# A change to a kernel

A Trainium2 kernel in raw Bass. Each change is traced through the code before it is run; then its result is given, and at the end why.

## The inputs

From the reference program:

~~~python
kernel_name = 'mk_cond_seq_d1_seqx_r4_389f8b'
_drawn_inputs = setup_inputs
def setup_inputs(seed: int=0):
    np.random.seed(seed)
    _w = jnp.asarray
    def _rec_inputs():
        import jax
        import jax.numpy as jnp
        _rk = jax.random.key(seed)
        x = -0.0003929 + 0.9999 * jax.random.normal(jax.random.fold_in(_rk, 1), (32, 256, 256), jnp.float32)
        _lenS = 256 - jax.random.randint(jax.random.fold_in(_rk, 7), (32,), 0, max(1, 256 // 4) + 1, jnp.int32)
        _lenS2 = 256 - jax.random.randint(jax.random.fold_in(_rk, 8), (32,), 0, max(1, 256 // 4) + 1, jnp.int32)
        cond_256 = -0.0209273 + 1.04763 * jax.random.normal(jax.random.fold_in(_rk, 11), (32, 64), jnp.float32)
        return (x, cond_256)
    x, cond_256 = _rec_inputs()
    def _L0_cond_setup():
        import jax, jax.numpy as jnp
        import numpy as np
        EPS = 1e-06
        def act_quant(x):
            scale = 127.0 / jnp.clip(jnp.max(jnp.abs(x), axis=-1, keepdims=True), 1e-05, None)
            return jnp.clip(jnp.round(x * scale), -128.0, 127.0) / scale
        def weight_quant(w):
            scale = 1.0 / jnp.clip(jnp.mean(jnp.abs(w)), 1e-05, None)
            return jnp.clip(jnp.round(w * scale), -1.0, 1.0) / scale
        key = jax.random.key(seed)
        k0, k1, k2, k3, k4 = jax.random.split(key, 5)
        B, S, D, FF, C = (4, 1024, 256, 1024, 64)
        return {'x': jax.random.normal(k0, (B, S, D), jnp.float32), 'cond': jax.random.normal(k1, (B, C), jnp.float32), 'norm_w': jax.random.normal(k2, (D, C), jnp.float32) * 0.02, 'up_w': jax.random.normal(k3, (2 * FF, D), jnp.float32) * 0.02, 'down_w': jax.random.normal(k4, (D, FF), jnp.float32) * 0.02}
    _L0_cond_all = _L0_cond_setup()
    _L0_cond_in = {k: v for k, v in _L0_cond_all.items() if k in ('norm_w', 'up_w', 'down_w')}
    del _L0_cond_all
    return {'x': x, 'cond_256': cond_256, 'L0_cond_norm_w': _L0_cond_in['norm_w'], 'L0_cond_up_w': _L0_cond_in['up_w'], 'L0_cond_down_w': _L0_cond_in['down_w']}
def setup_inputs(seed=0):
    import zlib
    import numpy as np
    out = dict(_drawn_inputs(seed))
    spreads = {}
    factors = {'cond_256': 8.0, 'L0_cond_norm_w': 8.0}
    for name, (base, spread) in spreads.items():
        noise = np.random.default_rng([zlib.crc32(name.encode()), seed]).standard_normal(out[name].shape)
        drawn = base * np.exp(spread * noise) if base else spread * noise
        out[name] = jnp.asarray(drawn.astype(out[name].dtype))
    for name, factor in factors.items():
        out[name] = (out[name] * factor).astype(out[name].dtype)
    return out
~~~

## The kernel

This version passes the check below.

~~~python
from contextlib import ExitStack
import concourse.bass as bass
from concourse import mybir
P = 128
def build(nc, x, x_t, cond_t, norm_w_t, up_w_t, down_w_t, out):
    fp32, fp32r, bf16, i16 = mybir.dt.float32, mybir.dt.float32r, mybir.dt.bfloat16, mybir.dt.int16
    ALU, ACT, AX = mybir.AluOpType, mybir.ActivationFunctionType, mybir.AxisListType
    B, _, _, D = x.shape
    D = x.shape[3]
    TPB = x.shape[2]
    C = cond_t.shape[0]
    KD = D // P
    NP = up_w_t.shape[0]
    W = up_w_t.shape[4]
    FF = NP * W
    KF = FF // P
    TILES = B * TPB
    UNIT = 4
    UNITS = TILES // UNIT
    RMS_EPS = 1e-6
    CLIP = 1e-5
    ROUND = 1.5 * 2.0 ** 23
    LAG = 3
    ctx = ExitStack()
    with ctx:
        def sb(name, shape, dt):
            return ctx.enter_context(nc.sbuf_tensor(name, shape, dt))
        def ps(name, shape, dt):
            return ctx.enter_context(nc.psum_tensor(name, shape, dt))
        def sem(name):
            return ctx.enter_context(nc.semaphore(name))
        up_raw = sb("up_raw", [P, NP * 2, KD, W], fp32)
        up_hi = sb("up_hi", [P, NP * 2, KD, W], fp32r)
        up_lo = sb("up_lo", [P, NP * 2, KD, W], fp32r)
        down_raw = sb("down_raw", [P, KF, D], fp32)
        down_tmp = sb("down_tmp", [P, KF, D], fp32)
        down_t = sb("down_t", [P, KF, D], bf16)
        cond_sb = sb("cond_sb", [C, B], fp32)
        norm_sb = sb("norm_sb", [C, D], fp32)
        scale_t = sb("scale_t", [P, KD, B], fp32)
        ones = sb("ones", [P, P], fp32)
        minus_half = sb("minus_half", [P, 1], fp32)
        rms_eps = sb("rms_eps", [P, 1], fp32)
        abs_sum = sb("abs_sum", [P, 1], fp32)
        mean_abs = sb("mean_abs", [P, 1], fp32)
        down_scale = sb("down_scale", [P, 1], fp32)
        x_all = sb("x_all", [P, B, TPB, D], fp32)
        xt_in = [sb(f"xt_in{i}", [P, KD, TPB, P], fp32) for i in range(2)]
        scaled = [sb(f"scaled{i}", [P, KD, P], fp32) for i in range(2)]
        a_hi = [sb(f"a_hi{i}", [P, KD, P], fp32r) for i in range(2)]
        a_lo = [sb(f"a_lo{i}", [P, KD, P], fp32r) for i in range(2)]
        squares = [sb(f"squares{i}", [P, D], fp32) for i in range(2)]
        mean_sq = sb("mean_sq", [P, UNIT], fp32)
        mean_sq_eps = sb("mean_sq_eps", [P, UNIT], fp32)
        rstd = sb("rstd", [P, UNIT], fp32)
        gelu = [sb(f"gelu{i}", [P, W], fp32) for i in range(NP)]
        h = [sb(f"h{i}", [P, FF], fp32) for i in range(2)]
        h_max = sb("h_max", [P, UNIT], fp32)
        q_step = sb("q_step", [P, UNIT], fp32)
        q_scale = sb("q_scale", [P, UNIT], fp32)
        y_scale = sb("y_scale", [P, UNIT], fp32)
        q_rounded = [sb(f"q_rounded{i}", [P, FF], fp32) for i in range(2)]
        q = [sb(f"q{i}", [P, FF], bf16) for i in range(2)]
        q_t = [sb(f"q_t{i}", [P, KF, P], bf16) for i in range(UNIT)]
        y_sb = [sb(f"y_sb{i}", [P, TPB, D], fp32) for i in range(2)]
        p_gate = [ps(f"p_gate{i}", [P, W], fp32) for i in range(NP)]
        p_val = [ps(f"p_val{i}", [P, W], fp32) for i in range(NP)]
        p_y = [ps(f"p_y{i}", [P, 512], fp32) for i in range(2)]
        up_in = [sem(f"up_in{i}") for i in range(NP * 2 * KD)]
        down_in = sem("down_in")
        cond_in = sem("cond_in")
        norm_in = sem("norm_in")
        xt_landed = [sem(f"xt_landed{i}") for i in range(2)]
        x_landed = [sem(f"x_landed{i}") for i in range(2)]
        stored = [sem(f"stored{i}") for i in range(2)]
        consts_ready = sem("consts_ready")
        pool_step = sem("pool_step")
        dve_step = sem("dve_step")
        scale_done = sem("scale_done")
        scale_ready = sem("scale_ready")
        up_hi_ready = sem("up_hi_ready")
        up_lo_ready = sem("up_lo_ready")
        abs_ready = sem("abs_ready")
        total_done = sem("total_done")
        ternary_step = sem("ternary_step")
        down_ready = sem("down_ready")
        y_scale_ready = sem("y_scale_ready")
        a_ready = sem("a_ready")
        squares_done = sem("squares_done")
        rstd_ready = sem("rstd_ready")
        gate_done = sem("gate_done")
        val_done = sem("val_done")
        gelu_done = sem("gelu_done")
        h_done = sem("h_done")
        q_rounded_ready = sem("q_rounded_ready")
        q_ready = sem("q_ready")
        qt_landed = [sem(f"qt_landed{i}") for i in range(UNIT)]
        y_done = sem("y_done")
        y_ready = sem("y_ready")
        def units(eng, body, last=None):
            body(0, True)
            with eng.Fori(1, UNITS) as u:
                body(u, False)
        block = ctx.enter_context(nc.Block())
        @block.sync
        def _(sp):
            def load_xt(u, i):
                sp.dma_start(xt_in[i][:, :, :, :], x_t[bass.ds(2 * u + i, 1)]).then_inc(xt_landed[i], 16)
            def load_x(u, i):
                b = 2 * u + i
                sp.dma_start(x_all[:, bass.ds(b, 1), :, :],
                             x[bass.ds(b, 1)].rearrange("b p j d -> p b j d")).then_inc(x_landed[i], 16)
            def store(u, i):
                b = 2 * u + i
                sp.wait_ge(y_ready, UNIT * u + TPB * i + TPB)
                sp.dma_start(out[bass.ds(b, 1)].rearrange("b p j d -> p b j d"),
                             y_sb[i][:, :, :].rearrange("p (b j) d -> p b j d", b=1)).then_inc(stored[i], 16)
            tiles = sp.alloc_register("tiles")
            def transpose(u, j):
                count = UNIT * u + j + 1
                if not isinstance(u, int):
                    sp.reg_mov(tiles, count)
                    count = tiles
                sp.wait_ge(q_ready, 1)
                sp.wait_ge(q_ready, count)
                sp.dma_start_transpose(q_t[j][:, :, :], q[j % 2][:, :]).then_inc(qt_landed[j], 16)
            def load_up(c):
                for k in range(KD):
                    sp.dma_start(up_raw[:, c, k, :], up_w_t[c // 2, c % 2, :, k, :]).then_inc(up_in[c * KD + k], 16)
            load_xt(0, 0)
            load_up(0)
            load_up(1)
            load_x(0, 0)
            load_up(2)
            load_up(3)
            sp.dma_start(down_raw[:, :, :], down_w_t).then_inc(down_in, 16)
            load_xt(0, 1)
            load_x(0, 1)
            def unit(u, first, last):
                for j in range(UNIT):
                    i = j // TPB
                    if j >= 1:
                        transpose(u, j - 1)
                    elif not first:
                        transpose(u - 1, UNIT - 1)
                    if j % TPB == 0 and not first:
                        store(u - 1, i)
                    if j % TPB == TPB - 1 and not last:
                        sp.wait_ge(a_ready, UNIT * u + TPB * (i + 1))
                        sp.wait_ge(squares_done, UNIT * u + TPB * (i + 1))
                        load_xt(u + 1, i)
                        load_x(u + 1, i)
            unit(0, True, False)
            with sp.Fori(1, UNITS - 1) as u:
                unit(u, False, False)
            unit(UNITS - 1, False, True)
            transpose(UNITS - 1, UNIT - 1)
            for i in range(2):
                store(UNITS - 1, i)
            for i in range(2):
                sp.wait_ge(stored[i], 16 * (UNITS + 1))
        @block.gpsimd
        def _(pool):
            pool.memset(ones[:, :], 1.0).then_inc(consts_ready, 1)
            pool.memset(minus_half[:, :], -0.5).then_inc(pool_step, 1)
            pool.memset(rms_eps[:, :], RMS_EPS).then_inc(pool_step, 1)
            pool.wait_ge(pool_step, 2)
            pool.wait_ge(scale_ready, 1)
            BEFORE, PER_TILE = 2, 3
            def tile(u, j, first):
                i, half, s = j // TPB, j % TPB, j % 2
                t = UNIT * u + j
                step = BEFORE + PER_TILE * t
                b = 2 * u + i
                if half == 0:
                    pool.wait_ge(xt_landed[i], 16 * (u + 1))
                if not (first and j < 2):
                    pool.wait_ge(val_done, NP * (t - 1))
                scale = scale_t[:, :, bass.ds(b, 1)].to_broadcast([P, KD, P])
                def mean():
                    pool.wait_ge(squares_done, t + 1)
                    pool.tensor_tensor(mean_sq_eps[:, j:j + 1], mean_sq[:, j:j + 1], rms_eps[:, :],
                                       ALU.add).then_inc(pool_step, 1)
                def product():
                    pool.tensor_tensor(scaled[s][:, :, :], xt_in[i][:, :, half, :], scale,
                                       ALU.mult).then_inc(pool_step, 1)
                    pool.tensor_tensor(a_hi[s][:, :, :], xt_in[i][:, :, half, :], scale,
                                       ALU.mult).then_inc(pool_step, 1)
                def low_part():
                    pool.tensor_tensor(a_lo[s][:, :, :], scaled[s][:, :, :], a_hi[s][:, :, :].bitcast(fp32),
                                       ALU.subtract).then_inc(a_ready, 1)
                if first:
                    product()
                    pool.wait_ge(pool_step, step + 2)
                    low_part()
                    mean()
                    pool.wait_ge(pool_step, step + 3)
                else:
                    mean()
                    product()
                    pool.wait_ge(pool_step, step + 3)
                    low_part()
                pool.tensor_tensor(rstd[:, j:j + 1], mean_sq_eps[:, j:j + 1], minus_half[:, :],
                                   ALU.pow).then_inc(rstd_ready, 1)
            def unit(u, first):
                for j in range(UNIT):
                    tile(u, j, first)
            units(pool, unit)
        @block.scalar
        def _(act):
            def square(u, j, first=False):
                if not (first and j < 2):
                    act.wait_ge(squares_done, UNIT * u + j - 1)
                i = j // TPB
                if j % TPB == 0:
                    act.wait_ge(x_landed[i], 16 * (u + 1))
                b = 2 * u + i
                act.activation(squares[j % 2][:, :], x_all[:, bass.ds(b, 1), j % TPB, :].rearrange("p b d -> p (b d)"), ACT.Square,
                               scale=D ** -0.5, accum_out=mean_sq[:, j:j + 1]).then_inc(squares_done, 1)
            def integers(u, j, first):
                t = UNIT * u + j
                act.wait_ge(q_rounded_ready, t + 1)
                if not (first and j < 2):
                    before = (u, j - 2) if j >= 2 else (u - 1, j - 2 + UNIT)
                    act.wait_ge(qt_landed[before[1]], 16 * (before[0] + 1))
                act.activation(q[j % 2][:, :], q_rounded[j % 2][:, :], ACT.Copy, bias=-ROUND).then_inc(q_ready, 1)
            act.preload_act_table(ACT.Gelu)
            act.dma_start(cond_sb[:, :], cond_t).then_inc(cond_in, 16)
            act.dma_start(norm_sb[:, :], norm_w_t).then_inc(norm_in, 16)
            for c in range(NP * 2):
                for k in range(KD):
                    act.wait_ge(up_in[c * KD + k], 16)
                    act.activation(up_hi[:, c, k, :], up_raw[:, c, k, :], ACT.Copy).then_inc(up_hi_ready, 1)
                if c == 1:
                    square(0, 0, True)
            square(0, 1, True)
            def unit(u, first, last=False):
                for j in range(UNIT):
                    t = UNIT * u + j
                    act.wait_ge(rstd_ready, t + 1)
                    for c in range(NP):
                        act.wait_ge(gate_done, NP * t + c + 1)
                        if not (first and j == 0):
                            act.wait_ge(h_done, NP * (t - 1) + c + 1)
                        act.activation(gelu[c][:, :], p_gate[c][:, :], ACT.Gelu,
                                       scale=rstd[:, j:j + 1]).then_inc(gelu_done, 1)
                        if c == 0 and j >= 1:
                            integers(u, j - 1, first)
                        elif c == 0 and not first:
                            integers(u - 1, UNIT - 1, False)
                    if first and j == 0:
                        act.wait_ge(down_in, 16)
                        act.activation(down_tmp[:, :, :], down_raw[:, :, :], ACT.Abs,
                                       accum_out=abs_sum[:, :]).then_inc(abs_ready, 1)
                    if j + 2 < UNIT:
                        square(u, j + 2)
                    elif not last:
                        square(u + 1, j + 2 - UNIT)
            unit(0, True)
            with act.Fori(1, UNITS - 1) as u:
                unit(u, False)
            unit(UNITS - 1, False, last=True)
            integers(UNITS - 1, UNIT - 1, False)
        @block.vector
        def _(dve):
            for i in range(2):
                dve.sem_inc(stored[i], 16)
            dve.wait_ge(scale_done, 1)
            nc.vector.tensor_scalar(scale_t[:, :, :], p_y[0][:, 0:KD * B].rearrange("p (k b) -> p k b", k=KD),
                                    1.0, None, ALU.add).then_inc(scale_ready, 1)
            for c in range(NP * 2 * KD):
                dve.wait_ge(up_hi_ready, c + 1)
                cols = (slice(None), c // KD, c % KD, slice(None))
                nc.vector.tensor_tensor(up_lo[cols], up_raw[cols], up_hi[cols].bitcast(fp32),
                                        ALU.subtract).then_inc(up_lo_ready, 1)
            def ternary():
                dve.wait_ge(total_done, 1)
                nc.vector.tensor_scalar(mean_abs[:, :], p_y[1][:, 0:1], 1.0 / (FF * D), CLIP,
                                        ALU.mult, ALU.max).then_inc(ternary_step, 1)
                dve.wait_ge(ternary_step, 1)
                nc.vector.reciprocal(down_scale[:, :], mean_abs[:, :]).then_inc(ternary_step, 1)
                dve.wait_ge(ternary_step, 2)
                nc.vector.tensor_scalar(down_tmp[:, :, :], down_raw[:, :, :], down_scale[:, 0:1], ROUND,
                                        ALU.mult, ALU.add).then_inc(ternary_step, 1)
                dve.wait_ge(ternary_step, 3)
                nc.vector.tensor_scalar(down_tmp[:, :, :], down_tmp[:, :, :], ROUND, 1.0,
                                        ALU.subtract, ALU.min).then_inc(ternary_step, 1)
                dve.wait_ge(ternary_step, 4)
                nc.vector.tensor_scalar(down_t[:, :, :], down_tmp[:, :, :], -1.0, None,
                                        ALU.max).then_inc(down_ready, 1)
            PER_TILE = 3
            def finish(u, j):
                i, half = j // TPB, j % TPB
                t = UNIT * u + j
                dve.wait_ge(y_done, t + 1)
                dve.wait_ge(y_scale_ready, t + 1)
                if half == 0:
                    dve.wait_ge(stored[i], 16 * (u + 1))
                nc.vector.scalar_tensor_tensor(y_sb[i][:, half, :], p_y[j % 2][:, 0:D], y_scale[:, j:j + 1],
                                               x_all[:, bass.ds(2 * u + i, 1), half, :].rearrange("p b d -> p (b d)"),
                                               op0=ALU.mult, op1=ALU.add).then_inc(y_ready, 1)
            def unit(u, first):
                for j in range(UNIT):
                    t, s = UNIT * u + j, j % 2
                    step = PER_TILE * t
                    dve.wait_ge(rstd_ready, t + 1)
                    for c in range(NP):
                        dve.wait_ge(val_done, NP * t + c + 1)
                        dve.wait_ge(gelu_done, NP * t + c + 1)
                        nc.vector.scalar_tensor_tensor(h[s][:, c * W:(c + 1) * W], p_val[c][:, :],
                                                       rstd[:, j:j + 1], gelu[c][:, :],
                                                       op0=ALU.mult, op1=ALU.mult).then_inc(h_done, 1)
                        if c == 0:
                            if j >= LAG:
                                finish(u, j - LAG)
                            elif not first:
                                finish(u - 1, j - LAG + UNIT)
                    dve.wait_ge(h_done, NP * (t + 1))
                    nc.vector.tensor_reduce(h_max[:, j:j + 1], h[s][:, :], axis=AX.X, op=ALU.max,
                                            apply_absolute_value=True).then_inc(dve_step, 1)
                    dve.wait_ge(dve_step, step + 1)
                    nc.vector.tensor_scalar(q_step[:, j:j + 1], h_max[:, j:j + 1], CLIP, 1.0 / 127.0,
                                            ALU.max, ALU.mult).then_inc(dve_step, 1)
                    dve.wait_ge(dve_step, step + 2)
                    nc.vector.reciprocal(q_scale[:, j:j + 1], q_step[:, j:j + 1]).then_inc(dve_step, 1)
                    if not (first and j < 2):
                        dve.wait_ge(q_ready, t - 1)
                    dve.wait_ge(dve_step, step + 3)
                    nc.vector.tensor_scalar(q_rounded[s][:, :], h[s][:, :], q_scale[:, j:j + 1], ROUND,
                                            ALU.mult, ALU.add).then_inc(q_rounded_ready, 1)
                    if first and j == 0:
                        ternary()
                    nc.vector.tensor_scalar(y_scale[:, j:j + 1], q_step[:, j:j + 1], mean_abs[:, 0:1], None,
                                            ALU.mult).then_inc(y_scale_ready, 1)
            unit(0, True)
            with dve.Fori(1, UNITS) as u:
                unit(u, False)
            for j in range(UNIT - LAG, UNIT):
                finish(UNITS - 1, j)
        @block.tensor
        def _(pe):
            pe.wait_ge(cond_in, 16)
            pe.wait_ge(norm_in, 16)
            for k in range(KD):
                last = nc.tensor.matmul(p_y[0][:, k * B:(k + 1) * B], norm_sb[:, k * P:(k + 1) * P], cond_sb[:, :],
                                        start=True, stop=True)
            last.then_inc(scale_done, 1)
            def up(u, j, c, first):
                s = j % 2
                t = UNIT * u + j
                if c == 0:
                    pe.wait_ge(a_ready, t + 1)
                for which, bank, done, read in ((0, p_gate[c], gate_done, gelu_done), (1, p_val[c], val_done, h_done)):
                    col = 2 * c + which
                    if not (first and j == 0):
                        pe.wait_ge(read, NP * (t - 1) + c + 1)
                    products = [(a_lo[s], up_hi, up_hi_ready), (a_hi[s], up_lo, up_lo_ready), (a_hi[s], up_hi, None)]
                    for n, (a, w, part) in enumerate(products):
                        for k in range(KD):
                            if first and j == 0 and part is not None:
                                pe.wait_ge(part, col * KD + k + 1)
                            last = nc.tensor.matmul(bank[:, :], a[:, k, :], w[:, col, k, :],
                                                    start=(n == 0 and k == 0),
                                                    stop=(n == len(products) - 1 and k == KD - 1))
                    last.then_inc(done, 1)
            def down(u, j, first):
                t = UNIT * u + j
                pe.wait_ge(qt_landed[j], 16 * (u + 1))
                if not (first and j < 2):
                    pe.wait_ge(y_ready, t - 1)
                elif j == 0:
                    pe.wait_ge(down_ready, 1)
                for k in range(KF):
                    last = nc.tensor.matmul(p_y[j % 2][:, 0:D], q_t[j][:, k, :], down_t[:, k, :],
                                            start=(k == 0), stop=(k == KF - 1))
                last.then_inc(y_done, 1)
            def unit(u, first):
                for j in range(UNIT):
                    up(u, j, 0, first)
                    if j >= LAG:
                        down(u, j - LAG, first)
                    elif not first:
                        down(u - 1, j - LAG + UNIT, False)
                    if first and j == 1:
                        pe.wait_ge(consts_ready, 1)
                        pe.wait_ge(abs_ready, 1)
                        nc.tensor.matmul(p_y[1][:, 0:1], ones[:, :], abs_sum[:, :], start=True,
                                         stop=True).then_inc(total_done, 1)
                    up(u, j, 1, first)
            unit(0, True)
            with pe.Fori(1, UNITS) as u:
                unit(u, False)
            for j in range(UNIT - LAG, UNIT):
                down(UNITS - 1, j, False)
def kernel(x, cond_256, L0_cond_norm_w, L0_cond_up_w, L0_cond_down_w):
    import numpy as np
    import concourse.bacc as bacc
    from concourse.bass_utils import run_bass_kernel_spmd
    B, S, D = x.shape
    KD, TPB = D // P, S // P
    FF = L0_cond_down_w.shape[1]
    W = 512
    tokens = np.ascontiguousarray(x).reshape(B, P, TPB, D)
    laid = {
        "x": tokens,
        "x_t": np.ascontiguousarray(tokens.reshape(B, P, TPB, KD, P).transpose(0, 4, 3, 2, 1)),
        "cond_t": np.ascontiguousarray(np.asarray(cond_256).T),
        "norm_w_t": np.ascontiguousarray(np.asarray(L0_cond_norm_w).T),
        "up_w_t": np.ascontiguousarray(
            np.asarray(L0_cond_up_w).reshape(2, FF // W, W, KD, P)[::-1].transpose(1, 0, 4, 3, 2)),
        "down_w_t": np.ascontiguousarray(np.asarray(L0_cond_down_w).reshape(D, FF // P, P).transpose(2, 1, 0)),
    }
    nc = bacc.Bacc("TRN2", target_bir_lowering=False, num_devices=1)
    args = [nc.dram_tensor(name, a.shape, mybir.dt.from_np(a.dtype), kind="ExternalInput").ap()
            for name, a in laid.items()]
    out = nc.dram_tensor("out", (B, P, TPB, D), mybir.dt.float32, kind="ExternalOutput").ap()
    build(nc, *args, out)
    r = run_bass_kernel_spmd(nc, [laid], core_ids=[0])
    return r.results[0]["out"].reshape(B, S, D)
~~~

## The check

Each version is built for the chip and then run in the instruction-level simulator with its race detector on. The run must end, and the outputs must be finite and agree with the reference within bounds. A version can fail by a data race, a semaphore race, a deadlock, NaN or inf, wrong values, a read of memory that it has not written, or a refusal by the build. The simulator fills memory that was never written with NaN and refuses most reads of bytes that still belong to an earlier tile. The race detector takes semaphore waits and drains, with what follows from them, as order. Queue order serves between TensorE's matmuls and transposes, except in the row-tile case below; on another engine it does not order a compute instruction's write after an earlier compute instruction's read, whatever the distance. It also counts as data races, when nothing orders them, two engines on one PSUM bank and 32-partition quadrant, reads included; two matmuls from different row tiles of one tiling mode into one bank and quadrant; and two Pool instructions in which different Q7 cores both read or both write the same 16 partitions, the cores being counted from each operand's start partition. A wait on an engine's compute instruction covers its earlier compute instructions. Most reads of SBUF or PSUM bytes last written under another tensor's name are refused, padding included.

## Change 1, to the kernel above

~~~diff
--- before.py
+++ after.py
@@ -20,6 +20,7 @@
     RMS_EPS = 1e-6
     CLIP = 1e-5
     ROUND = 1.5 * 2.0 ** 23
+    WARM = (6, 8)
     LAG = 3
     ctx = ExitStack()
     with ctx:
@@ -58,21 +59,26 @@
         h_max = sb("h_max", [P, UNIT], fp32)
         q_step = sb("q_step", [P, UNIT], fp32)
         q_scale = sb("q_scale", [P, UNIT], fp32)
-        y_scale = sb("y_scale", [P, UNIT], fp32)
+        y_scale = sb("y_scale", [P, 2 * UNIT], fp32)
         q_rounded = [sb(f"q_rounded{i}", [P, FF], fp32) for i in range(2)]
         q = [sb(f"q{i}", [P, FF], bf16) for i in range(2)]
-        q_t = [sb(f"q_t{i}", [P, KF, P], bf16) for i in range(UNIT)]
-        y_sb = [sb(f"y_sb{i}", [P, TPB, D], fp32) for i in range(2)]
+        q_t = [sb(f"q_t{i}", [P, KF, P], bf16) for i in range(2 * UNIT)]
+        y_sb = [sb(f"y_sb{i}", [P, TPB, D], fp32) for i in range(4)]
         p_gate = [ps(f"p_gate{i}", [P, W], fp32) for i in range(NP)]
         p_val = [ps(f"p_val{i}", [P, W], fp32) for i in range(NP)]
-        p_y = [ps(f"p_y{i}", [P, 512], fp32) for i in range(2)]
+        p_y = [ps(f"p_y{i}", [P, 512], fp32) for i in range(4)]
+        TAIL = TILES - UNIT - LAG
+        p_tail = [p_y[1], p_y[0], p_y[2], p_y[3], p_gate[0], p_val[0], p_gate[1]]
+        def y_bank(u, j):
+            static = isinstance(u, int) and UNIT * u + j >= TAIL
+            return p_tail[UNIT * u + j - TAIL] if static else p_y[j % 2]
         up_in = [sem(f"up_in{i}") for i in range(NP * 2 * KD)]
         down_in = sem("down_in")
         cond_in = sem("cond_in")
         norm_in = sem("norm_in")
         xt_landed = [sem(f"xt_landed{i}") for i in range(2)]
         x_landed = [sem(f"x_landed{i}") for i in range(2)]
-        stored = [sem(f"stored{i}") for i in range(2)]
+        stored = [sem(f"stored{i}") for i in range(4)]
         consts_ready = sem("consts_ready")
         pool_step = sem("pool_step")
         dve_step = sem("dve_step")
@@ -85,7 +91,9 @@
         ternary_step = sem("ternary_step")
         down_ready = sem("down_ready")
         y_scale_ready = sem("y_scale_ready")
+        first_a_ready = sem("first_a_ready")
         a_ready = sem("a_ready")
+        a_hi_ready = sem("a_hi_ready")
         squares_done = sem("squares_done")
         rstd_ready = sem("rstd_ready")
         gate_done = sem("gate_done")
@@ -94,9 +102,13 @@
         h_done = sem("h_done")
         q_rounded_ready = sem("q_rounded_ready")
         q_ready = sem("q_ready")
-        qt_landed = [sem(f"qt_landed{i}") for i in range(UNIT)]
+        qt_landed = [sem(f"qt_landed{i}") for i in range(2 * UNIT)]
         y_done = sem("y_done")
         y_ready = sem("y_ready")
+        def slot(u, j):
+            return (j + UNIT, 1) if isinstance(u, int) and u == UNITS - 1 else (j, u + 1)
+        def y_slot(u, i):
+            return i + 2 if isinstance(u, int) and u == UNITS - 1 else i
         def units(eng, body, last=None):
             body(0, True)
             with eng.Fori(1, UNITS) as u:
@@ -112,9 +124,10 @@
                              x[bass.ds(b, 1)].rearrange("b p j d -> p b j d")).then_inc(x_landed[i], 16)
             def store(u, i):
                 b = 2 * u + i
+                n = y_slot(u, i)
                 sp.wait_ge(y_ready, UNIT * u + TPB * i + TPB)
                 sp.dma_start(out[bass.ds(b, 1)].rearrange("b p j d -> p b j d"),
-                             y_sb[i][:, :, :].rearrange("p (b j) d -> p b j d", b=1)).then_inc(stored[i], 16)
+                             y_sb[n][:, :, :].rearrange("p (b j) d -> p b j d", b=1)).then_inc(stored[n], 16)
             tiles = sp.alloc_register("tiles")
             def transpose(u, j):
                 count = UNIT * u + j + 1
@@ -123,15 +136,18 @@
                     count = tiles
                 sp.wait_ge(q_ready, 1)
                 sp.wait_ge(q_ready, count)
-                sp.dma_start_transpose(q_t[j][:, :, :], q[j % 2][:, :]).then_inc(qt_landed[j], 16)
+                n, _ = slot(u, j)
+                sp.dma_start_transpose(q_t[n][:, :, :], q[j % 2][:, :]).then_inc(qt_landed[n], 16)
             def load_up(c):
                 for k in range(KD):
                     sp.dma_start(up_raw[:, c, k, :], up_w_t[c // 2, c % 2, :, k, :]).then_inc(up_in[c * KD + k], 16)
+            sp.dma_start(cond_sb[:, :], cond_t).then_inc(cond_in, 16)
+            sp.dma_start(norm_sb[:, :], norm_w_t).then_inc(norm_in, 16)
             load_xt(0, 0)
             load_up(0)
             load_up(1)
+            load_up(2)
             load_x(0, 0)
-            load_up(2)
             load_up(3)
             sp.dma_start(down_raw[:, :, :], down_w_t).then_inc(down_in, 16)
             load_xt(0, 1)
@@ -143,11 +159,13 @@
                         transpose(u, j - 1)
                     elif not first:
                         transpose(u - 1, UNIT - 1)
-                    if j % TPB == 0 and not first:
+                    if j % TPB == 0 and not first and not last:
                         store(u - 1, i)
                     if j % TPB == TPB - 1 and not last:
-                        sp.wait_ge(a_ready, UNIT * u + TPB * (i + 1))
-                        sp.wait_ge(squares_done, UNIT * u + TPB * (i + 1))
+                        if first:
+                            sp.wait_ge(first_a_ready, 1)
+                        sp.wait_ge(a_ready, UNIT * u + j)
+                        sp.wait_ge(squares_done, UNIT * u + j)
                         load_xt(u + 1, i)
                         load_x(u + 1, i)
             unit(0, True, False)
@@ -155,10 +173,12 @@
                 unit(u, False, False)
             unit(UNITS - 1, False, True)
             transpose(UNITS - 1, UNIT - 1)
+            for u in (UNITS - 2, UNITS - 1):
+                for i in range(2):
+                    store(u, i)
             for i in range(2):
-                store(UNITS - 1, i)
-            for i in range(2):
-                sp.wait_ge(stored[i], 16 * (UNITS + 1))
+                sp.wait_ge(stored[i], 16 * UNITS)
+                sp.wait_ge(stored[i + 2], 16)
         @block.gpsimd
         def _(pool):
             pool.memset(ones[:, :], 1.0).then_inc(consts_ready, 1)
@@ -170,7 +190,7 @@
             def tile(u, j, first):
                 i, half, s = j // TPB, j % TPB, j % 2
                 t = UNIT * u + j
-                step = BEFORE + PER_TILE * t
+                step = BEFORE + 1 + PER_TILE * (t - 1)
                 b = 2 * u + i
                 if half == 0:
                     pool.wait_ge(xt_landed[i], 16 * (u + 1))
@@ -189,7 +209,10 @@
                 def low_part():
                     pool.tensor_tensor(a_lo[s][:, :, :], scaled[s][:, :, :], a_hi[s][:, :, :].bitcast(fp32),
                                        ALU.subtract).then_inc(a_ready, 1)
-                if first:
+                if first and j == 0:
+                    mean()
+                    pool.wait_ge(pool_step, BEFORE + 1)
+                elif first:
                     product()
                     pool.wait_ge(pool_step, step + 2)
                     low_part()
@@ -222,16 +245,15 @@
                 act.wait_ge(q_rounded_ready, t + 1)
                 if not (first and j < 2):
                     before = (u, j - 2) if j >= 2 else (u - 1, j - 2 + UNIT)
-                    act.wait_ge(qt_landed[before[1]], 16 * (before[0] + 1))
+                    n, count = slot(*before)
+                    act.wait_ge(qt_landed[n], 16 * count)
                 act.activation(q[j % 2][:, :], q_rounded[j % 2][:, :], ACT.Copy, bias=-ROUND).then_inc(q_ready, 1)
             act.preload_act_table(ACT.Gelu)
-            act.dma_start(cond_sb[:, :], cond_t).then_inc(cond_in, 16)
-            act.dma_start(norm_sb[:, :], norm_w_t).then_inc(norm_in, 16)
             for c in range(NP * 2):
                 for k in range(KD):
                     act.wait_ge(up_in[c * KD + k], 16)
                     act.activation(up_hi[:, c, k, :], up_raw[:, c, k, :], ACT.Copy).then_inc(up_hi_ready, 1)
-                if c == 1:
+                if c == 2:
                     square(0, 0, True)
             square(0, 1, True)
             def unit(u, first, last=False):
@@ -268,38 +290,54 @@
             dve.wait_ge(scale_done, 1)
             nc.vector.tensor_scalar(scale_t[:, :, :], p_y[0][:, 0:KD * B].rearrange("p (k b) -> p k b", k=KD),
                                     1.0, None, ALU.add).then_inc(scale_ready, 1)
+            dve.wait_ge(xt_landed[0], 16)
+            dve.wait_ge(scale_ready, 1)
+            for k in range(KD):
+                last = nc.vector.tensor_scalar(a_hi[0][:, k, :], xt_in[0][:, k, 0, :], scale_t[:, k, 0:1], None,
+                                               ALU.mult)
+            last.then_inc(a_hi_ready, 1)
+            dve.wait_ge(a_hi_ready, 1)
+            for k in range(KD):
+                last = nc.vector.scalar_tensor_tensor(a_lo[0][:, k, :], xt_in[0][:, k, 0, :], scale_t[:, k, 0:1],
+                                                      a_hi[0][:, k, :].bitcast(fp32),
+                                                      op0=ALU.mult, op1=ALU.subtract)
+            last.then_inc(first_a_ready, 1)
             for c in range(NP * 2 * KD):
                 dve.wait_ge(up_hi_ready, c + 1)
                 cols = (slice(None), c // KD, c % KD, slice(None))
                 nc.vector.tensor_tensor(up_lo[cols], up_raw[cols], up_hi[cols].bitcast(fp32),
                                         ALU.subtract).then_inc(up_lo_ready, 1)
-            def ternary():
-                dve.wait_ge(total_done, 1)
-                nc.vector.tensor_scalar(mean_abs[:, :], p_y[1][:, 0:1], 1.0 / (FF * D), CLIP,
-                                        ALU.mult, ALU.max).then_inc(ternary_step, 1)
-                dve.wait_ge(ternary_step, 1)
-                nc.vector.reciprocal(down_scale[:, :], mean_abs[:, :]).then_inc(ternary_step, 1)
-                dve.wait_ge(ternary_step, 2)
-                nc.vector.tensor_scalar(down_tmp[:, :, :], down_raw[:, :, :], down_scale[:, 0:1], ROUND,
-                                        ALU.mult, ALU.add).then_inc(ternary_step, 1)
-                dve.wait_ge(ternary_step, 3)
-                nc.vector.tensor_scalar(down_tmp[:, :, :], down_tmp[:, :, :], ROUND, 1.0,
-                                        ALU.subtract, ALU.min).then_inc(ternary_step, 1)
-                dve.wait_ge(ternary_step, 4)
-                nc.vector.tensor_scalar(down_t[:, :, :], down_tmp[:, :, :], -1.0, None,
-                                        ALU.max).then_inc(down_ready, 1)
+            def ternary(stage):
+                if stage == 0:
+                    dve.wait_ge(total_done, 1)
+                    nc.vector.tensor_scalar(mean_abs[:, :], p_y[1][:, 0:1], 1.0 / (FF * D), CLIP,
+                                            ALU.mult, ALU.max).then_inc(ternary_step, 1)
+                    dve.wait_ge(ternary_step, 1)
+                    nc.vector.reciprocal(down_scale[:, :], mean_abs[:, :]).then_inc(ternary_step, 1)
+                    dve.wait_ge(ternary_step, 2)
+                    nc.vector.tensor_scalar(down_tmp[:, :, :], down_raw[:, :, :], down_scale[:, 0:1], ROUND,
+                                            ALU.mult, ALU.add).then_inc(ternary_step, 1)
+                if stage == 1:
+                    dve.wait_ge(ternary_step, 3)
+                    nc.vector.tensor_scalar(down_tmp[:, :, :], down_tmp[:, :, :], ROUND, 1.0,
+                                            ALU.subtract, ALU.min).then_inc(ternary_step, 1)
+                if stage == 2:
+                    dve.wait_ge(ternary_step, 4)
+                    nc.vector.tensor_scalar(down_t[:, :, :], down_tmp[:, :, :], -1.0, None,
+                                            ALU.max).then_inc(down_ready, 1)
             PER_TILE = 3
             def finish(u, j):
                 i, half = j // TPB, j % TPB
                 t = UNIT * u + j
                 dve.wait_ge(y_done, t + 1)
                 dve.wait_ge(y_scale_ready, t + 1)
-                if half == 0:
+                n, m = y_slot(u, i), slot(u, j)[0]
+                if half == 0 and n == i:
                     dve.wait_ge(stored[i], 16 * (u + 1))
-                nc.vector.scalar_tensor_tensor(y_sb[i][:, half, :], p_y[j % 2][:, 0:D], y_scale[:, j:j + 1],
+                nc.vector.scalar_tensor_tensor(y_sb[n][:, half, :], y_bank(u, j)[:, 0:D], y_scale[:, m:m + 1],
                                                x_all[:, bass.ds(2 * u + i, 1), half, :].rearrange("p b d -> p (b d)"),
                                                op0=ALU.mult, op1=ALU.add).then_inc(y_ready, 1)
-            def unit(u, first):
+            def unit(u, first, last=False):
                 for j in range(UNIT):
                     t, s = UNIT * u + j, j % 2
                     step = PER_TILE * t
@@ -310,7 +348,9 @@
                         nc.vector.scalar_tensor_tensor(h[s][:, c * W:(c + 1) * W], p_val[c][:, :],
                                                        rstd[:, j:j + 1], gelu[c][:, :],
                                                        op0=ALU.mult, op1=ALU.mult).then_inc(h_done, 1)
-                        if c == 0:
+                        if first and j == 1 and c == 0:
+                            ternary(1)
+                        if c == 0 and not last:
                             if j >= LAG:
                                 finish(u, j - LAG)
                             elif not first:
@@ -329,27 +369,40 @@
                     nc.vector.tensor_scalar(q_rounded[s][:, :], h[s][:, :], q_scale[:, j:j + 1], ROUND,
                                             ALU.mult, ALU.add).then_inc(q_rounded_ready, 1)
                     if first and j == 0:
-                        ternary()
-                    nc.vector.tensor_scalar(y_scale[:, j:j + 1], q_step[:, j:j + 1], mean_abs[:, 0:1], None,
+                        ternary(0)
+                    if first and j == 1:
+                        ternary(2)
+                    m = slot(u, j)[0]
+                    nc.vector.tensor_scalar(y_scale[:, m:m + 1], q_step[:, j:j + 1], mean_abs[:, 0:1], None,
                                             ALU.mult).then_inc(y_scale_ready, 1)
             unit(0, True)
-            with dve.Fori(1, UNITS) as u:
+            with dve.Fori(1, UNITS - 1) as u:
                 unit(u, False)
-            for j in range(UNIT - LAG, UNIT):
-                finish(UNITS - 1, j)
+            unit(UNITS - 1, False, last=True)
+            for t in range(TILES - UNIT - LAG, TILES):
+                finish(t // UNIT, t % UNIT)
         @block.tensor
         def _(pe):
+            def warm(n):
+                for _ in range(n):
+                    nc.tensor.matmul(p_val[1][:, 0:P], ones[:, :], ones[:, :], start=True, stop=True)
+            pe.wait_ge(consts_ready, 1)
+            warm(WARM[0])
             pe.wait_ge(cond_in, 16)
             pe.wait_ge(norm_in, 16)
             for k in range(KD):
                 last = nc.tensor.matmul(p_y[0][:, k * B:(k + 1) * B], norm_sb[:, k * P:(k + 1) * P], cond_sb[:, :],
                                         start=True, stop=True)
             last.then_inc(scale_done, 1)
+            warm(WARM[1])
             def up(u, j, c, first):
                 s = j % 2
                 t = UNIT * u + j
                 if c == 0:
-                    pe.wait_ge(a_ready, t + 1)
+                    if first and j == 0:
+                        pe.wait_ge(first_a_ready, 1)
+                    else:
+                        pe.wait_ge(a_ready, t)
                 for which, bank, done, read in ((0, p_gate[c], gate_done, gelu_done), (1, p_val[c], val_done, h_done)):
                     col = 2 * c + which
                     if not (first and j == 0):
@@ -365,33 +418,41 @@
                     last.then_inc(done, 1)
             def down(u, j, first):
                 t = UNIT * u + j
-                pe.wait_ge(qt_landed[j], 16 * (u + 1))
-                if not (first and j < 2):
+                n, count = slot(u, j)
+                pe.wait_ge(qt_landed[n], 16 * count)
+                bank = y_bank(u, j)
+                if bank in p_gate:
+                    pe.wait_ge(gelu_done, NP * (TILES - 1) + p_gate.index(bank) + 1)
+                elif bank in p_val:
+                    pe.wait_ge(h_done, NP * (TILES - 1) + p_val.index(bank) + 1)
+                elif bank in p_y[:2] and not (first and j < 2):
                     pe.wait_ge(y_ready, t - 1)
-                elif j == 0:
+                if first and j == 0:
                     pe.wait_ge(down_ready, 1)
                 for k in range(KF):
-                    last = nc.tensor.matmul(p_y[j % 2][:, 0:D], q_t[j][:, k, :], down_t[:, k, :],
+                    last = nc.tensor.matmul(bank[:, 0:D], q_t[n][:, k, :], down_t[:, k, :],
                                             start=(k == 0), stop=(k == KF - 1))
                 last.then_inc(y_done, 1)
-            def unit(u, first):
+            def unit(u, first, last=False):
                 for j in range(UNIT):
                     up(u, j, 0, first)
-                    if j >= LAG:
+                    if last:
+                        pass
+                    elif j >= LAG:
                         down(u, j - LAG, first)
                     elif not first:
                         down(u - 1, j - LAG + UNIT, False)
                     if first and j == 1:
-                        pe.wait_ge(consts_ready, 1)
                         pe.wait_ge(abs_ready, 1)
                         nc.tensor.matmul(p_y[1][:, 0:1], ones[:, :], abs_sum[:, :], start=True,
                                          stop=True).then_inc(total_done, 1)
                     up(u, j, 1, first)
             unit(0, True)
-            with pe.Fori(1, UNITS) as u:
+            with pe.Fori(1, UNITS - 1) as u:
                 unit(u, False)
-            for j in range(UNIT - LAG, UNIT):
-                down(UNITS - 1, j, False)
+            unit(UNITS - 1, False, last=True)
+            for t in range(TILES - UNIT - LAG, TILES):
+                down(t // UNIT, t % UNIT, False)
 def kernel(x, cond_256, L0_cond_norm_w, L0_cond_up_w, L0_cond_down_w):
     import numpy as np
     import concourse.bacc as bacc
~~~

### Trace

1. Hunks, in order.
 - `WARM = (6, 8)`: counts of added matmuls.
 - Buffers: `y_scale` to 8 columns, `q_t` to 8, `y_sb` to 4, `p_y` to 4 banks; `TAIL`, `p_tail`, `y_bank` choose banks. `stored` to 4.
 - New semaphores `first_a_ready`, `a_hi_ready`; `qt_landed` to 8; helpers `slot`, `y_slot`.
 - SP: stores and transposes use the slots; cond and norm loads move to SP; `load_up(2)` goes before `load_x(0, 0)`; refill waits become `UNIT * u + j`; the last unit's stores move to the end; new final waits.
 - Pool: `step` is rebased; of `mean()`, `product()` and `low_part()`, tile 0 does only `mean()`.
 - Act: `slot` in `integers`; the first square after `c == 2`.
 - DVE: computes tile 0's `a_hi[0]`, `a_lo[0]`; `ternary` in three stages; `finish` uses slots and banks; seven finishes move to the tail.
 - PE: warm matmuls into `p_val[1]`; new `a_ready` counts; `down` with tail banks; seven downs at the end.

2. Sizes. B=32, TPB=2, KD=2, NP=2, W=512, FF=1024, KF=8, TILES=64, UNITS=16. PSUM: 2+2+4 = 8 banks of 2 KiB, exactly the 16 KiB. SBUF per partition in KiB: up 48, down 20, x_all 64, xt_in 4, scaled and a 6, squares 2, gelu 4, h 8, q_rounded 8, q 4, q_t 16, y_sb 8, small about 2; near 194. The Trainium skill's SBUF page gives about 208 usable. Fits.

3. Pool counts. Memsets bring `pool_step` to 2; tile 0's mean makes 3, matching `BEFORE + 1`. Tile 1: step = 3, products give 5 = `step + 2`, mean gives 6 = `step + 3`. Tile 4: step = 12, mean and products end at 15. Tile 63: step = 189, ends at 192. Each tile from 1 on adds three, so the counts agree.

4. Is `a_ready` off by one? Tile 0 no longer increments it, so tile t leaves it at t. PE waits `a_ready, t` for t≥1 and `first_a_ready` for tile 0. Correct.

5. Tile 0 on DVE. `dve.wait_ge(xt_landed[0], 16)` and `scale_ready` precede the reads of `xt_in[0]` and `scale_t[:, k, 0:1]` (b=0). Both `a_hi` writes are covered by `a_hi_ready` on the last one; both `a_lo` writes by `first_a_ready`. Operands are SBUF, the scalars [P,1], and fp32r output on DVE is as for `up_lo`. Result: (x·scale) minus the rounded part, the same arithmetic as Pool's. Pool first writes slot 0 at tile 2, behind `val_done >= 2`, which follows PE's tile 0, which follows `first_a_ready`. Ordered. `scaled[0]` is first written at tile 2 and read after that.

6. Refills. For u=0, i=0 SP waits `first_a_ready` (DVE's reads of half 0) and `a_ready >= 1` (Pool's tile 1, whose low part waited for both products). For i=1, j=3: `a_ready >= 3`, tile 3. For u=14, j=1: `a_ready >= 57`, tile 57. `xt_in` is free each time. Both waiters on `xt_landed[0]`, DVE and Pool, have passed before the next increments.

7. The `squares_done` wait drops from `4u+2` to `4u+1`. Could the later load overwrite unread `x_all`, or fill `x_landed` early? `x_all` has one slot per b, so there is no overwrite. For the semaphore, the only waiter is the half-0 square: tile 4u for i=0, tile 4u+2 for i=1. `squares_done >= 4u+1` and `>= 4u+3` each include that square. The wait has passed before new increments begin.

8. Startup. The warm matmuls wait `consts_ready`, read `ones` (128×128 fp32), and write 128 columns of `p_val[1]`, start and stop set. The next writer is PE itself with `start` over the whole bank; DVE reads it only after `val_done`. DVE's read of `p_y[0]` for `scale_t` is in another bank. The cond and norm loads run on SP with no wait before them. Act's square at c=2 needs `load_x(0, 0)`, issued without a wait. No cycle there.

9. `ternary`. Stage 0 at tile 0 needs `total_done`: PE issues it after `up(0,1,0)`, which needs `a_ready 1`, gelu and h of tile 0, then Act's Abs after tile 0's gelus. None wait on stage 0. `y_scale` of tile 0 reads `mean_abs`, already covered by `ternary_step >= 1`. Stage 1 waits 3, stage 2 waits 4; down_ready arrives in tile 1 and `down(0, 0)` comes at j=3. `p_y[1]` is overwritten only by `down(0, 1)`, later in PE order than the `down_ready` wait. Closed.

10. Tail split. In the loop u runs 1..14; at u=14, j=3 tile 56 is finished, with the register form using `p_y[0]`. The tail is tiles 57..63, seven, and `TAIL` = 57. Both DVE and PE use the same integer t, so both pick: 57 `p_y[1]`, 58 `p_y[0]`, 59 `p_y[2]`, 60 `p_y[3]`, 61 `p_gate[0]`, 62 `p_val[0]`, 63 `p_gate[1]`.

11. Bank reuse. Tile 57: `y_ready >= 56`, so tile 55's read of `p_y[1]` is over. Tile 58: `>= 57`, tile 56's read. `p_y[2]`, `p_y[3]` are fresh. Tile 61: `gelu_done >= 127`, tile 63's c=0 read by Act. Tile 62: `h_done >= 127`, DVE's read of `p_val[0]`. Tile 63: `gelu_done >= 128`. The Trainium skill's PSUM page makes same-bank engine overlap an error; each such pair has a wait.

12. Do delayed downs see overwritten `q_t`? Tiles 57..59 stay in `q_t[1..3]` with count 15 (240); unit 15 goes to `q_t[4..7]` with count 1. `transpose(14, 3)` from the last unit has u−1=14, slot 3. Act's `integers(14, 3)` waits slot 1 at 240, `integers(15, 0)` slot 2 at 240, `integers(15, 2)` slot 4 at 16. No two uses of a semaphore are pending for the late waiters.

13. `y_scale`: unit 14 keeps columns 0..3, unit 15 writes 4..7, and finish reads by the same `slot`. Earlier column reuse is covered by DVE's own `dve_step` waits, issued after the preceding finish.

14. Stores. Loop units 1..14 store u−1 = 0..13; the end stores 14 and 15. `finish(14, 2)` waits `stored[1] >= 240`: initial 16 plus stores 0..13 = 240, the last issued in unit 14 at `y_ready >= 56`, reached by tile 55's finish. Unit 15 uses `y_sb[2..3]`, fresh, without that wait. Final: `stored[0]` = 16 + 15·16 = 256 = `16 * UNITS`; `stored[2]` = 16.

15. Does removing finishes from the last unit starve anything? The last unit's PE, Act, DVE and SP wait only on rstd, a, gate, val, gelu, h, q and qt. Tail PE then needs transposes, including `transpose(15, 3)`, issued before SP's tail stores. PE's `y_ready` waits are at most 57, already met. No cycle.

16. Membership tests such as `bank in p_gate` depend on tensor-handle equality, not printed; identity comparison gives the right branch.

17. Weighing: no fault was found. The riskiest new accesses are the downs into `p_gate` and `p_val`, closed by `pe.wait_ge(gelu_done, NP * (TILES - 1) + ...)` and its `h_done` twin. The loosened `squares_done` wait closes because the half-0 square is still included. A pass is forecast.

Verdict before the run: it passes the check (chance of passing: 88 in 100).

### Result

The version passed the check.

## Why change 1 passed

A near version failed with a semaphore race:

~~~text
SemaphoreRace: Pool (I-215) increments semaphore 129:a_ready from 1 to 2 and is not ordered after PE (I-1026)'s wait for it >= 1, which can be met by DVE (I-608) (incremented it to 1) and also by this update: on hardware the wait may pass after either.
~~~

From that version to this one (the hunks that bear on the fault; 8 others are left out):

~~~diff
--- before.py
+++ after.py
@@ -87,4 +92,5 @@
         down_ready = sem("down_ready")
         y_scale_ready = sem("y_scale_ready")
+        first_a_ready = sem("first_a_ready")
         a_ready = sem("a_ready")
         a_hi_ready = sem("a_hi_ready")
@@ -154,6 +163,8 @@
                         store(u - 1, i)
                     if j % TPB == TPB - 1 and not last:
-                        sp.wait_ge(a_ready, UNIT * u + TPB * (i + 1))
-                        sp.wait_ge(squares_done, UNIT * u + TPB * (i + 1))
+                        if first:
+                            sp.wait_ge(first_a_ready, 1)
+                        sp.wait_ge(a_ready, UNIT * u + j)
+                        sp.wait_ge(squares_done, UNIT * u + j)
                         load_xt(u + 1, i)
                         load_x(u + 1, i)
@@ -290,5 +302,5 @@
                                                       a_hi[0][:, k, :].bitcast(fp32),
                                                       op0=ALU.mult, op1=ALU.subtract)
-            last.then_inc(a_ready, 1)
+            last.then_inc(first_a_ready, 1)
             for c in range(NP * 2 * KD):
                 dve.wait_ge(up_hi_ready, c + 1)
@@ -386,5 +400,8 @@
                 t = UNIT * u + j
                 if c == 0:
-                    pe.wait_ge(a_ready, t + 1)
+                    if first and j == 0:
+                        pe.wait_ge(first_a_ready, 1)
+                    else:
+                        pe.wait_ge(a_ready, t)
                 for which, bank, done, read in ((0, p_gate[c], gate_done, gelu_done), (1, p_val[c], val_done, h_done)):
                     col = 2 * c + which
~~~

The easiest place to break was tile 0's move from Pool to DVE, which gives the left matmul operand two producers.

In the near version DVE ended tile 0 with `last.then_inc(a_ready, 1)`, Pool's `low_part()` for tile 1 also incremented `a_ready`, and PE's tile 0 wait was `pe.wait_ge(a_ready, t + 1)`, that is >= 1. Pool's tile 1 waits for nothing PE does in tile 0, nor for DVE's increment, so either increment could meet that wait. The message names exactly this: Pool I-215 taking `a_ready` from 1 to 2, PE I-1026 waiting for >= 1, DVE I-608. The rule, as the message shows it, is that a wait must not be satisfiable by another engine's increment that is ordered neither after the wait nor after the increments that the wait counted.

Here DVE increments `first_a_ready`, and PE takes `pe.wait_ge(first_a_ready, 1)` for tile 0 and `pe.wait_ge(a_ready, t)` afterwards. `a_ready` then has one incrementer, Pool, reaching t after tile t. SP follows the split: `first_a_ready` in unit 0, then `UNIT * u + j`, which is 1 and 3 there.

The tail banks hold too. Tile 61 enters `p_gate[0]` only at `gelu_done >= 127`, tile 62 `p_val[0]` at `h_done >= 127`, and tile 63 `p_gate[1]` at `gelu_done >= 128`.

On a chip. No chip run of this version is shown, and a pass in the simulator leaves that open.

The trace in hindsight. Steps 4 to 6 decided it, with 10 and 11 for the banks. Step 4 checked counts only; it did not say that PE's wait can now be met by one engine's increments alone, which the near version lacked.

Step 1 is false in "seven finishes move to the tail": three (tiles 61 to 63) were already there, so four move and the tail then holds seven.

Step 9 is false in "`p_y[1]` is overwritten only by `down(0, 1)`": that is the first overwrite, and the later odd tiles through 57 write it too.

Step 15 is false in "wait only on rstd, a, gate, val, gelu, h, q and qt": Act also waits on `q_rounded_ready`, `squares_done` and `x_landed`, and DVE on `dve_step`. None of these needs a tail finish, so both conclusions stand.

Step 16 rested on unprinted handle equality; the run settles that for the simulator.

To carry over. When the first tile of a pipeline is moved to another engine, check that no wait on the shared ready semaphore can be met by an increment of either engine that is ordered neither after the wait nor after the increments that the wait counts, and recount every waiter after the split.
